# A change to a kernel

A Trainium2 kernel in raw Bass. Each change is traced through the code before it is run; then its result is given, and at the end why.

## The inputs

From the reference program:

~~~python
kernel_name = 'mk_prb_d1_jaxref_r4_c99b77'
~~~

The reference program's inputs, by name, type and shape:

~~~text
L0_attn_hidden_states: float32 [4, 2048, 256]
L0_attn_Wq: float32 [256, 256]
L0_attn_bq: float32 [256]
L0_attn_Wk: float32 [256, 256]
L0_attn_bk: float32 [256]
L0_attn_Wv: float32 [256, 256]
L0_attn_bv: float32 [256]
L0_attn_Wo: float32 [256, 256]
L0_attn_bo: float32 [256]
L0_ffn_wg: float32 [256, 16]
L0_ffn_bg: float32 [16]
L0_ffn_w1: float32 [16, 256, 64]
L0_ffn_b1: float32 [16, 64]
L0_ffn_w2: float32 [16, 64, 256]
L0_ffn_b2: float32 [16, 256]
L0_ffn_gamma: float32 [256]
L0_ffn_beta: float32 [256]
~~~

## The kernel

This version passes the check below. Parts that the changes do not touch are left out, as marked.

~~~python
from contextlib import ExitStack
import concourse.bass as bass
from concourse import mybir
from concourse.alu_op_type import AluOpType as ALU
# ... lines 5 to 10 stand in the diff
P = 128
B, S, D = 4, 2048, 256
H = 16
HD = D // H
E, F = 16, 64
TOPK_TOKENS = S // 2
TOKENS = B * S
TILES = TOKENS // P
BLK = 512
TPB = BLK // P
NBLK = TOKENS // BLK
BPS = S // BLK
ST = S // P
KC = D // P
EP = E // 2
HEADS = B * H
EPS_LN, EPS_GATE = 1e-5, 1e-6
SCALE = float(HD) ** -0.5
PARTS = 3
Q_ORDER = [(0, 3), (1, 2), (2, 1)]
K_ORDER = [(0, 3), (0, 2), (0, 1)]
FEAT = 6 * HD
SHIFT = PARTS
VW = 32
class Chain:
    def __init__(self, eng, sem, base=0):
        self.eng, self.sem, self.base, self.n = eng, sem, base, 0
    def __call__(self, ins):
        self.n += 1
        ins.then_inc(self.sem, 1)
        self.eng.wait_ge(self.sem, self.base + self.n)
def wait_apart(eng, sem, value, passed):
    eng.wait_ge(sem, value)
    eng.sem_inc(passed, 1)
def build(nc, x, wqT, wkT, wvT, woT, bq, bk, bv, bo, wg, bg, w1, b1, w2, b2, gamma, beta, out):
    top = ExitStack()
    with top:
        def sb(name, shape, dt=F32, ctx=top):
            return ctx.enter_context(nc.sbuf_tensor(name, shape, dt))
        def ps(name, shape, ctx):
            return ctx.enter_context(nc.psum_tensor(name, shape, F32))
        def sem(name):
            return top.enter_context(nc.semaphore(name))
# ... lines 54 to 60 stand in the diff
        x_blocks = x.rearrange("(n t p) d -> n p t d", p=P, t=TPB)
# ... lines 62 to 75 stand in the diff
            stats_all = sb("stats_all", [P, TILES, 2], ctx=early)
            minus_half = sb("minus_half", [P, TPB], ctx=early)
            mid = ExitStack()
            with mid:
                wqT_sb = sb("wqT_sb", [P, KC, D], ctx=mid)
                wkT_sb = sb("wkT_sb", [P, KC, D], ctx=mid)
                wvg_sb = sb("wvg_sb", [P, KC, D + E], ctx=mid)
                bg_bc = sb("bg_bc", [P, E], ctx=mid)
                bv_bc = sb("bv_bc", [P, D], ctx=mid)
                bq_col = sb("bq_col", [P, KC], ctx=mid)
                bqs_col = sb("bqs_col", [P, KC], ctx=mid)
                bk_col = sb("bk_col", [P, KC], ctx=mid)
# ... lines 88 to 93 stand in the diff
                with ExitStack() as st:
                    project(nc, sem, lambda *a: sb(*a, ctx=st), lambda *a: ps(*a, ctx=st), locals())
            with ExitStack() as st:
                experts(nc, sem, lambda *a: sb(*a, ctx=st), lambda *a: ps(*a, ctx=st), locals())
        with ExitStack() as st:
            attend(nc, sem, lambda *a: sb(*a, ctx=st), lambda *a: ps(*a, ctx=st), locals())
        with ExitStack() as st:
# ... lines 101 to 120 stand in the diff
        def _(pool):
            pool.memset(t["ident"][:, :], 0.0).then_inc(made, 1)
            pool.memset(t["minus_half"][:, :], -0.5)
# ... lines 124 to 129 stand in the diff
            dve.tensor_tensor(t["shift_bc"][:, :], t["shift_bc"][:, :], t["bo_bc"][:, :], ALU.add)
            dve.tensor_scalar(t["bqs_col"][:, :], t["bq_col"][:, :], SCALE, None, ALU.mult)
def norm(nc, sem, sb, ps, t):
    x_in = [sb(f"x_in{u}", [P, TPB, D]) for u in range(2)]
    xn = [sb(f"xn{u}", [P, TPB, D]) for u in range(2)]
    xT = [sb(f"xT{u}", [P, KC, BLK]) for u in range(2)]
    bn = [sb(f"bn{u}", [P, TPB, 6]) for u in range(2)]
    mv = [sb(f"mv{u}", [P, TPB, 2]) for u in range(2)]
    var = [sb(f"var{u}", [P, TPB]) for u in range(2)]
    rstd = [sb(f"rstd{u}", [P, TPB]) for u in range(2)]
    xT_ps = [ps(f"xT_ps{c}", [P, BLK]) for c in range(KC)]
    vg_ps = ps("vg_ps", [P, TPB, BLK])
    logits, v_all, tok_all, stats = t["logits"], t["v_all"], t["tok_all"], t["stats_all"]
    v_view = v_all[:, :, :, :, :].rearrange("p b h s d -> p b s h d")
    x_loaded = [sem(f"n_x_loaded{u}") for u in range(2)]
    bn_done, mv_done, rstd_done = sem("n_bn"), sem("n_mv"), sem("n_rstd")
    pool_chain = sem("n_pool")
# ... lines 147 to 153 left out
    with nc.Block() as block:
        @block.sync
        def _(sp):
            with sp.Fori(0, NBLK // 2) as i:
                for u in range(2):
                    blk = i * 2 + u
                    sp.wait_ge(xn_done, blk + 1)
                    sp.dma_start(x_in[u][:, :, :], t["x_blocks"][ds(blk, 1)].rearrange("n p t d -> (n p) t d")).then_inc(x_loaded[u], 16)
        @block.vector
        def _(dve):
            dve.sem_inc(xn_done, 2)
            dve.sem_inc(taken, TPB)
            dve.sem_inc(logits_taken, 1)
            def statistics(blk, i, u):
                dve.wait_ge(x_loaded[u], i * 16 + 16)
                dve.wait_ge(rstd_done, blk + 1)
                for k in range(TPB):
                    ins = dve.bn_stats(bn[u][:, k, :], x_in[u][:, k, :])
                ins.then_inc(bn_done, 1)
                wait_apart(dve, bn_done, blk + 1, t["passed"][0])
                for k in range(TPB):
                    ins = dve.bn_aggr(mv[u][:, k, :], bn[u][:, k, :])
                ins.then_inc(mv_done, 1)
            def scale(blk, u):
                dve.wait_ge(rstd_done, blk + 3)
                dve.wait_ge(transposed, blk * 2 + 1)
                for k in range(TPB):
                    ins = dve.tensor_scalar(xn[u][:, k, :], x_in[u][:, k, :], mv[u][:, k, 0:1],
                                            rstd[u][:, k:k + 1], ALU.subtract, ALU.mult)
                ins.then_inc(xn_done, 1)
            def take(blk):
                for k in range(TPB):
                    dve.wait_ge(projected, blk * TPB + k + 1 + 2 * TPB)
                    dve.tensor_tensor(
                        v_view[:, ds(blk // BPS, 1), ds((blk % BPS) * TPB + k, 1), :, :].rearrange("p b s h d -> p (b s h) d"),
                        vg_ps[:, k, 0:D].rearrange("p (h d) -> p h d", h=H),
                        t["bv_bc"][:, :].rearrange("p (h d) -> p h d", h=H), ALU.add).then_inc(taken, 1)
                dve.tensor_tensor(logits[:, ds(blk * TPB, TPB), :], vg_ps[:, :, D:D + E],
                                  t["bg_bc"][:, :].unsqueeze(1).broadcast_to([P, TPB, E]),
                                  ALU.add).then_inc(logits_taken, 1)
# ... lines 194 to 211 left out
        def _(pool):
            pool.sem_inc(rstd_done, 2)
            with pool.Fori(0, NBLK // 2) as i:
                for u in range(2):
                    blk = i * 2 + u
                    wait_apart(pool, mv_done, blk + 1, t["passed"][2])
                    pool.tensor_scalar(var[u][:, :], mv[u][:, :, 1], EPS_LN, None, ALU.add).then_inc(pool_chain, 1)
                    pool.tensor_copy(stats[:, ds(blk * TPB, TPB), 0], mv[u][:, :, 0])
                    pool.wait_ge(pool_chain, blk + 1)
                    pool.tensor_tensor(rstd[u][:, :], var[u][:, :], t["minus_half"][:, :], ALU.pow).then_inc(rstd_done, 1)
# ... lines 222 to 238 left out
        def _(pe):
            pe.sem_inc(transposed, 2)
            pe.sem_inc(projected, 2 * TPB)
            def transpose(blk, u):
                pe.wait_ge(xn_done, blk + 3)
                for c in range(KC):
                    pe.wait_ge(ps_freed, blk * 2 + c + 1)
                    for k in range(TPB):
                        ins = pe.transpose(xT_ps[c][:, k * P:(k + 1) * P], xn[u][:, k, c * P:(c + 1) * P], t["ident"][:, :])
                    ins.then_inc(transposed, 1)
            def project_tokens(blk, u):
                pe.wait_ge(xT_copied, blk * 2 + 2)
                for k in range(TPB):
# ... lines 252 to 254 left out
                    for c in range(KC):
                        ins = pe.matmul(vg_ps[:, k, 0:D + E], xT[u][:, c, k * P:(k + 1) * P], t["wvg_sb"][:, c, :],
# ... lines 257 to 266 left out
def project(nc, sem, sb, ps, t):
    M = 2 * KC
# ... lines 269 to 278 left out
    first = sem("p_first")
    rest_done = sem("p_rest")
    second = sem("p_second")
# ... lines 282 to 285 left out
    masked, mask_stored = sem("p_masked"), sem("p_mask_stored")
    chain = sem("p_chain")
# ... lines 288 to 295 left out
    gt = sb("gt", [B * E, S])
# ... lines 297 to 305 left out
    with nc.Block() as block:
        @block.tensor
        def _(pe):
            def chunks(lo, hi):
                with pe.Fori(lo, hi) as blk:
                    for m in range(M):
                        pe.wait_ge(first, blk * M + m + 1)
                        for c in range(KC):
                            half = m % KC
                            ins = pe.matmul(qk_ps[m][:, :], weights[m][:, c, half * P:(half + 1) * P],
                                            t["tok_all"][:, ds(blk, 1), c * BLK:(c + 1) * BLK].rearrange("p n s -> p (n s)"),
                                            start=(c == 0), stop=(c == KC - 1))
                        ins.then_inc(scored, 1)
            chunks(0, NBLK // 4)
            pe.wait_ge(routed, 1)
            for s in range(ST):
                ins = pe.transpose(route_ps[:, s * P:(s + 1) * P], tmp[:, s * B:(s + 1) * B, :].rearrange("p b e -> p (b e)"),
                                   t["ident"][:, :])
            ins.then_inc(route_t, 1)
            chunks(NBLK // 4, NBLK)
        @block.scalar
        def _(act):
            act.sem_inc(first, M)
            act.wait_ge(shifted, 1)
            act.activation(ex[:, :, :], lg[:, :, :], ACT.Exp).then_inc(exped, 1)
            def take_first(n, m, blk):
# ... lines 332 to 335 left out
                act.activation(parts[m][:, 0, :], qk_ps[m][:, :], ACT.Identity, bias=biases[m][:, m % KC:m % KC + 1],
                               scale=scales[m]).then_inc(first, 1)
            def take_second(n, m):
                act.wait_ge(rest_done, n + 1 + M)
                act.activation(parts[m][:, 1, :], rest[m][:, :], ACT.Copy).then_inc(second, 1)
            take_first(0, 0, 0)
            with act.Fori(0, NBLK - 1) as blk:
                for m in range(M):
                    take_first(blk * M + m + 1, (m + 1) % M, blk + (m + 1) // M)
                    take_second(blk * M + m, m)
            last = (NBLK - 1) * M
            for m in range(M):
                if m + 1 < M:
# ... lines 349 to 357 stand in the diff
            pool.sem_inc(third, M)
            pool.iota(order_i[:, :], pattern=[[-1, E]], base=E, channel_multiplier=0).then_inc(ordered, 1)
            def take_rest(n, m):
                pool.wait_ge(first, n + 1 + M)
                pool.wait_ge(third, n + 1)
                pool.tensor_tensor(rest[m][:, :], f32s[m][:, :], parts[m][:, 0, :], ALU.subtract).then_inc(rest_done, 1)
            def take_third(n, m):
                pool.wait_ge(second, n + 1)
                pool.tensor_tensor(parts[m][:, 2, :], rest[m][:, :], parts[m][:, 1, :], ALU.subtract).then_inc(third, 1)
            take_rest(0, 0)
            with pool.Fori(0, NBLK - 1) as blk:
# ... lines 369 to 371 left out
            last = (NBLK - 1) * M
# ... lines 373 to 377 left out
        def _(sp):
            for m in range(M):
                sp.sem_inc(stored[m], 16)
            with sp.Fori(0, NBLK) as blk:
                for m in range(M):
                    sp.wait_ge(third, blk * M + m + 1 + M)
                    row = (blk // BPS) * D + (m % KC) * P
                    sp.dma_start(targets[m][:, ds(row, P), ds((blk % BPS) * BLK, BLK)].rearrange("r p s -> p r s"),
                                 parts[m][:, :, :]).then_inc(stored[m], 16)
            for m in range(M):
                sp.wait_ge(stored[m], 16 * NBLK + 16)
        @block.vector
        def _(dve):
# ... lines 391 to 393 left out
            dve.tensor_tensor(lg[:, :, :], lg[:, :, :], wide(red), ALU.subtract).then_inc(shifted, 1)
# ... lines 395 to 425 left out
            STEP = 5
            with dve.Fori(0, 31) as i:
                step = Chain(dve, loop_chain, i * STEP)
                step(dve.tensor_scalar(junk, route_ps[:, :], cand[:, :].bitcast(F32), None, ALU.is_ge, ALU.add,
                                       accum_out=count[:, :]))
                step(dve.tensor_scalar(drop[:, :], count[:, :], TOPK_TOKENS - 0.5, -1.0, ALU.is_lt, ALU.mult))
                step(dve.tensor_tensor(drop[:, :], drop[:, :], bit[:, :], ALU.bitwise_and))
                step(dve.tensor_scalar(bit[:, :], bit[:, :], 1, None, ALU.logical_shift_right))
                step(dve.scalar_tensor_tensor(cand[:, :], cand[:, :], drop[:, :], bit[:, :], ALU.bitwise_xor, ALU.bitwise_or))
            bound = cand[:, :].bitcast(F32)
            do(dve.tensor_scalar(gt[:, :], route_ps[:, :], bound, None, ALU.is_gt, ALU.add, accum_out=count[:, :]))
            do(dve.tensor_scalar(need[:, :], count[:, :], -1.0, float(TOPK_TOKENS), ALU.mult, ALU.add))
            do(dve.tensor_scalar(eq[:, :], route_ps[:, :], bound, None, ALU.is_equal))
            do(dve.tensor_tensor_scan(cum[:, :], eq[:, :], eq[:, :], 0.0, ALU.add, ALU.max))
            do(dve.scalar_tensor_tensor(eq[:, :], cum[:, :], need[:, :], eq[:, :], ALU.is_le, ALU.mult))
# ... lines 441 to 454 stand in the diff
    rstd = sb("rstd_z", [P, TPB])
# ... lines 456 to 466 stand in the diff
    bn_done, mv_done, rstd_done, pool_chain = sem("e_bn"), sem("e_mv"), sem("e_rstd"), sem("e_pool")
    dve_chain = sem("e_dve")
    renormed = sem("e_renormed")
    scaled = sem("e_scaled")
    based = sem("e_based")
# ... lines 472 to 601 stand in the diff
    k_feat = [sb(f"k_feat{r}", [FEAT + SHIFT, S], BF16) for r in range(R)]
    prob = [sb(f"prob{r}", [P, S]) for r in range(R)]
    v_head = [sb(f"v_head{r}", [P, ST, VW]) for r in range(R)]
    att = [sb(f"att{r}", [P, BLK]) for r in range(R)]
    half_max = [sb(f"half_max{r}", [P, ST, 2]) for r in range(R)]
    row_max = [sb(f"row_max{r}", [P, ST]) for r in range(R)]
    left = sb("left", [P, ST])
# ... lines 609 to 619 left out
    LOADS = len(Q_ORDER) + len(K_ORDER)
    piece = sem("a_piece")
# ... lines 622 to 637 left out
    PER = 2
# ... lines 639 to 644 left out
    with nc.Block() as block:
        @block.gpsimd
        def _(pool):
# ... lines 648 to 655 left out
            def split_shift(n, r):
# ... lines 657 to 659 left out
                do = Chain(pool, chain_sem, n * LINKS)
# ... lines 661 to 664 left out
                pool.tensor_tensor(shift[:, 2, :], left[:, :], minus_one[:, :], ALU.mult).then_inc(shift_done, 1)
# ... lines 666 to 680 left out
        def _(sp):
            def feed(n, r):
                for parts, feat, order in ((t["q_parts"], q_feat[r], Q_ORDER), (t["k_parts"], k_feat[r], K_ORDER)):
                    at = 0
                    for first, count in order:
                        rows = parts[:, ds(n * HD, HD), :]
                        if parts is t["q_parts"]:
                            src = rows[first:first + 1].broadcast_to([count, HD, S])
                        else:
                            src = rows[first:first + count]
# ... lines 691 to 704 left out
            def step(g, r, more=True):
                put_shift(g + 1, (r + 1) % R)
                if more:
                    sp.wait_ge(scored, (g + 1) * ST * QB)
                    feed(g + R, r)
                put_att(g, r)
# ... lines 711 to 726 left out
        def _(act):
            act.sem_inc(exped, R)
            act.sem_inc(att_read, 1)
            def exps(g, it, r, kt, shift_of=None):
                for qb in range(QB):
# ... lines 732 to 735 left out
                    if qb == 0:
                        act.wait_ge(weighed, g * ST + kt + 1)
                    act.wait_ge(scored, n + 1)
                    act.activation(prob[(c // QB) % R][:, qb * BLK:(qb + 1) * BLK], s_ps[c % R][:, :], ACT.Exp).then_inc(exped, 1)
            def read_shift(n):
                act.wait_ge(shift_turned, n + 1)
                act.activation(shift_t[:, :], shift_ps, ACT.Copy).then_inc(shift_read, 1)
            def collect(g, it, r):
                act.wait_ge(weighed, (g + 1) * ST + 3)
                act.wait_ge(att_out[r], it * 16 + 16)
                act.activation(att[r][:, :], a_ps[:, :], ACT.Copy).then_inc(att_read, 1)
# ... lines 747 to 760 left out
        def _(pe):
            pe.sem_inc(weighed, R)
            def pass1(n, r, p, shift_before=True):
                pe.wait_ge(maxed, n * PAIRS + p + 1)
                if p == TURN_PIECE and shift_before:
                    pe.wait_ge(shift_read, n)
                qt, half = divmod(p, 2)
                for k in range(2):
                    key = half * 2 * BLK + k * BLK
                    ins = pe.matmul(m_ps[p % 2][:, k * BLK:(k + 1) * BLK], q_feat[r][0:FEAT, qt * P:(qt + 1) * P],
                                    k_feat[r][0:FEAT, key:key + BLK], start=True, stop=True)
                ins.then_inc(piece, 1)
            def turn(n, more=True):
                if more:
                    pe.wait_ge(maxed, (n + 1) * PAIRS + TURN_PIECE - 1 + 2)
                wait_apart(pe, shift_done, n + 1, t["passed"][1])
                pe.transpose(shift_ps, shift[:, :, :].rearrange("p k q -> p (k q)"), ident16[:, :]).then_inc(shift_turned, 1)
            def score(g, r, kt, qb):
                n = (g * ST + kt) * QB + qb
                c = (r * ST + kt) * QB + qb
                pe.wait_ge(exped, n + 1)
                pe.matmul(s_ps[c % R][:, :], k_feat[r][:, kt * P:(kt + 1) * P], q_feat[r][:, qb * BLK:(qb + 1) * BLK],
                          start=True, stop=True).then_inc(scored, 1)
            def weigh(g, r, kt):
                if kt == 0:
                    pe.wait_ge(v_ready, g + 1)
                    pe.wait_ge(att_read, g + 1)
                pe.wait_ge(exped, (g * ST + kt) * QB + QB + R)
                for qb in range(QB):
                    ins = pe.matmul(a_ps[qb * VW:(qb + 1) * VW, :], v_head[r][:, kt, :],
                                    prob[(r * ST + kt) % R][:, qb * BLK:(qb + 1) * BLK],
                                    start=(kt == 0), stop=(kt == ST - 1))
# ... lines 793 to 813 stand in the diff
                nr, ar = (r + 1) % R, (r + 2) % R
                for kt in range(1, AFTER):
                    p = EARLY + (kt - 1) * PER
                    pieces = [(g + 1, nr, p + k) for k in range(PER)] if following else []
                    key_tile(g, r, kt, (g, r, kt - 1), pieces)
                if after:
                    wait_fed(r + 2, it)
# ... lines 821 to 827 stand in the diff
                    key_tile(g + 1, nr, 0, (g, r, ST - 1), early[-1])
                else:
                    weigh(g, r, ST - 1)
            pe.wait_ge(consts16, 1)
            wait_fed(0, 0)
            for p in range(PAIRS):
                pass1(0, 0, p, shift_before=False)
# ... lines 835 to 848 left out
        def _(dve):
# ... lines 850 to 852 left out
            dve.sem_inc(maxed, 2)
            def maxima(n, r):
                for p in range(PAIRS):
                    dve.wait_ge(piece, n * PAIRS + p + 1)
# ... lines 857 to 863 left out
            with dve.Fori(1, HEADS // R) as i:
                for r in range(R):
                    maxima(i * R + r, r)
            maxima(HEADS - 1, (HEADS - 1) % R)
            dve.wait_ge(sums_in, 16)
            dve.reciprocal(sums[:, :], sums[:, :]).then_inc(sums_inverted, 1)
def sum_rows(t, half):
    return t["att_dram"].rearrange("n (j r) s -> (n j) r s", r=VW)[half * P:(half + 1) * P, HD, :]
def output(nc, sem, sb, ps, t):
# ... lines 873 to 878 stand in the diff
    loaded = [sem(f"o_loaded{u}") for u in range(2)]
    stored = [sem(f"o_stored{u}") for u in range(2)]
    divided = sem("o_divided")
    projected = sem("o_projected")
    added = sem("o_added")
# ... lines 884 to 889 stand in the diff
            def load(blk, u):
                sp.wait_ge(projected, blk * 2 + 2)
                for c in range(KC):
                    heads, j = ds((blk // BPS) * H + c * (H // KC), H // KC), ds(blk % BPS, 1)
                    sp.dma_start(num[u][:, c, :], sums_at[heads, j, 0:HD, :].rearrange("n j r s -> (n j) r s")).then_inc(loaded[u], 16)
                    sp.dma_start(inv[u][:, c, :], inverses[heads, j, :].broadcast_to([H // KC, HD, BLK])).then_inc(loaded[u], 16)
# ... lines 896 to 907 left out
        def _(dve):
            dve.sem_inc(added, 4)
            def divide(blk, i, u):
                dve.wait_ge(loaded[u], (i + 1) * 64)
                dve.tensor_tensor(num[u][:, :, :], num[u][:, :, :], inv[u][:, :, :], ALU.mult).then_inc(divided, 1)
            def add(blk, i, u):
                dve.wait_ge(stored[u], i * 16 + 16)
                for j in range(2):
                    dve.wait_ge(projected, blk * 2 + j + 5)
                    dve.tensor_tensor(res[u][:, 2 * j:2 * j + 2, :], y_ps[2 * u + j][:, :, :],
                                      t["tok_all"][:, ds(blk, 1), 2 * j * D:(2 * j + 2) * D].rearrange("p n (k d) -> p (n k) d", k=2),
                                      ALU.add).then_inc(added, 1)
# ... lines 920 to 922 left out
            with dve.Fori(0, NBLK // 2 - 1) as i:
                divide(i * 2 + 1, i, 1)
                add(i * 2, i, 0)
                divide(i * 2 + 2, i + 1, 0)
                add(i * 2 + 1, i, 1)
            divide(NBLK - 1, NBLK // 2 - 1, 1)
            add(NBLK - 2, NBLK // 2 - 1, 0)
            add(NBLK - 1, NBLK // 2 - 1, 1)
# ... lines 931 to 936 stand in the diff
                    pe.wait_ge(divided, blk + 1)
                    for j in range(2):
                        pe.wait_ge(added, blk * 2 + j + 1)
# ... lines 940 to 946 stand in the diff
        def _(act):
            for u in range(2):
                act.sem_inc(stored[u], 16)
            with act.Fori(0, NBLK // 2) as i:
                for u in range(2):
                    blk = i * 2 + u
                    act.wait_ge(added, blk * 2 + 6)
                    act.dma_start(t["out_blocks"][ds(blk, 1)].rearrange("n p t d -> (n p) t d"), res[u][:, :, :]).then_inc(stored[u], 16)
            for u in range(2):
                act.wait_ge(stored[u], 16 * (NBLK // 2 + 1))
# ... lines 957 to 980 left out
~~~

## The check

Each version is built for the chip and then run in the instruction-level simulator with its race detector on. The run must end, and the outputs must be finite and agree with the reference within bounds. A version can fail by a data race, a semaphore race, a deadlock, NaN or inf, wrong values, a read of memory that it has not written, or a refusal by the build. The simulator fills memory that was never written with NaN and refuses most reads of bytes that still belong to an earlier tile. The race detector takes semaphore waits and drains, with what follows from them, as order. Queue order serves between TensorE's matmuls and transposes, except in the row-tile case below; on another engine it does not order a compute instruction's write after an earlier compute instruction's read, whatever the distance. It also counts as data races, when nothing orders them, two engines on one PSUM bank and 32-partition quadrant, reads included; two matmuls from different row tiles of one tiling mode into one bank and quadrant; and two Pool instructions in which different Q7 cores both read or both write the same 16 partitions, the cores being counted from each operand's start partition. A wait on an engine's compute instruction covers its earlier compute instructions. Most reads of SBUF or PSUM bytes last written under another tensor's name are refused, padding included.

## Change 1, to the kernel above

~~~diff
--- before.py
+++ after.py
@@ -5,6 +5,7 @@
 F32 = mybir.dt.float32
 BF16 = mybir.dt.bfloat16
 I32 = mybir.dt.int32
+F32R = mybir.dt.float32r
 ACT = mybir.ActivationFunctionType
 AX = mybir.AxisListType
 ds = bass.ds
@@ -54,7 +55,6 @@
         q_parts = nc.dram_tensor("q_parts", [PARTS, B * D, S], BF16).ap()
         k_parts = nc.dram_tensor("k_parts", [PARTS, B * D, S], BF16).ap()
         att_dram = nc.dram_tensor("att_dram", [HEADS, P, BLK], F32).ap()
-        mask_f = nc.dram_tensor("mask_f", [B * E, S], F32).ap()
         mask_b = nc.dram_tensor("mask_b", [B * E, S], BF16).ap()
         inverse_dram = nc.dram_tensor("inverse_dram", [HEADS * BPS, BLK], F32).ap()
         passed = [sem(f"passed_{e}") for e in ("dve", "pe", "pool")]
@@ -62,14 +62,12 @@
         out_blocks = out.rearrange("(n t p) d -> n p t d", p=P, t=TPB)
         tok_all = sb("tok_all", [P, NBLK, KC * BLK])
         v_all = sb("v_all", [P, B, H, ST, HD])
-        woT_sb = sb("woT_sb", [P, KC, D])
         ident = sb("ident", [P, P])
         warm = sb("warm", [P, 1])
         setup_stage = ExitStack()
         early = setup_stage
         with early:
-            w1_sb = sb("w1_sb", [P, KC, E * F], ctx=early)
-            b2_sb = sb("b2_sb", [E, D], ctx=early)
+            b2_rows = sb("b2_rows", [PARTS * E, D], BF16, ctx=early)
             b1_col = sb("b1_col", [P, EP], ctx=early)
             gamma_bc = sb("gamma_bc", [P, D], ctx=early)
             shift_bc = sb("shift_bc", [P, D], ctx=early)
@@ -88,6 +86,9 @@
                 logits = sb("logits", [P, TILES, E], ctx=mid)
                 with ExitStack() as st:
                     bo_bc = sb("bo_bc", [P, D], ctx=st)
+                    b2_sb = sb("b2_sb", [E, D], ctx=st)
+                    b2_left = sb("b2_left", [E, D], ctx=st)
+                    b2_parts = sb("b2_parts", [E, PARTS, D], BF16, ctx=st)
                     setup(nc, sem, locals())
                 with ExitStack() as st:
                     norm(nc, sem, lambda *a: sb(*a, ctx=st), lambda *a: ps(*a, ctx=st), locals())
@@ -101,20 +102,24 @@
             output(nc, sem, lambda *a: sb(*a, ctx=st), lambda *a: ps(*a, ctx=st), locals())
 def setup(nc, sem, t):
     loaded, made, base = sem("setup_loaded"), sem("setup_made"), sem("setup_sum")
+    b2_in, b2_split, b2_chain = sem("setup_b2_in"), sem("setup_b2_split"), sem("setup_b2_chain")
     with nc.Block() as block:
         @block.sync
         def _(sp):
             loads = [(dst, t[w].rearrange("(c p) n -> p c n", p=P)) for w, dst in
                      (("wvT", t["wvg_sb"][:, :, 0:D]), ("wg", t["wvg_sb"][:, :, D:D + E]),
-                      ("wqT", t["wqT_sb"][:, :, :]), ("wkT", t["wkT_sb"][:, :, :]),
-                      ("woT", t["woT_sb"][:, :, :]), ("w1", t["w1_sb"][:, :, :]))]
-            loads.append((t["b2_sb"][:, :], t["b2"]))
+                      ("wqT", t["wqT_sb"][:, :, :]), ("wkT", t["wkT_sb"][:, :, :]))]
             loads += [(t[c][:, :], t[a]) for c, a in (("b1_col", "b1"), ("bq_col", "bq"), ("bk_col", "bk"))]
             loads += [(t[c][:, :], t[a].partition_broadcast(P)) for c, a in
                       (("gamma_bc", "gamma"), ("shift_bc", "beta"), ("bo_bc", "bo"),
                        ("bg_bc", "bg"), ("bv_bc", "bv"))]
+            sp.dma_start(t["b2_sb"][:, :], t["b2"]).then_inc(b2_in, 16)
             for dst, src in loads:
                 sp.dma_start(dst, src).then_inc(loaded, 16)
+            sp.wait_ge(b2_split, 1)
+            for k in range(PARTS):
+                sp.dma_start(t["b2_rows"][k * E:(k + 1) * E, :], t["b2_parts"][:, k, :]).then_inc(b2_in, 16)
+            sp.wait_ge(b2_in, 16 * (PARTS + 1))
             sp.wait_ge(loaded, 16 * len(loads))
             sp.sem_inc(base, 1)
         @block.gpsimd
@@ -124,6 +129,12 @@
             pool.wait_ge(made, 1)
             pool.affine_select(out=t["ident"][:, :], in_=t["ident"][:, :], compare_op=ALU.not_equal,
                                fill=1.0, base=0, pattern=[[-1, P]], channel_multiplier=1)
+            pool.wait_ge(b2_in, 16)
+            chain = Chain(pool, b2_chain)
+            chain(pool.tensor_copy(t["b2_parts"][:, 0, :], t["b2_sb"][:, :]))
+            chain(pool.tensor_tensor(t["b2_left"][:, :], t["b2_sb"][:, :], t["b2_parts"][:, 0, :], ALU.subtract))
+            chain(pool.tensor_copy(t["b2_parts"][:, 1, :], t["b2_left"][:, :]))
+            pool.tensor_tensor(t["b2_parts"][:, 2, :], t["b2_left"][:, :], t["b2_parts"][:, 1, :], ALU.subtract).then_inc(b2_split, 1)
         @block.vector
         def _(dve):
             dve.wait_ge(base, 1)
@@ -349,9 +360,8 @@
                     take_first(last + m + 1, m + 1, NBLK - 1)
                 take_second(last + m, m)
             act.wait_ge(masked, 1)
-            act.dma_start(t["mask_f"], gt[:, :]).then_inc(mask_stored, 16)
             act.dma_start(t["mask_b"], mask16).then_inc(mask_stored, 16)
-            act.wait_ge(mask_stored, 32)
+            act.wait_ge(mask_stored, 16)
         @block.gpsimd
         def _(pool):
             pool.sem_inc(rest_done, M)
@@ -441,14 +451,20 @@
             do(dve.tensor_tensor(gt[:, :], gt[:, :], eq[:, :], ALU.add))
             dve.tensor_copy(mask16, gt[:, :]).then_inc(masked, 1)
 def experts(nc, sem, sb, ps, t):
-    w2_sb = sb("w2_sb", [P, EP, D])
-    w2_loaded = sem("e_w2_loaded")
-    mask_bc = [sb(f"mask_bc{u}", [P, EP, BLK], BF16) for u in range(2)]
-    mask_tok = [sb(f"mask_tok{u}", [E, BLK]) for u in range(2)]
-    x_in = [sb(f"xe_in{u}", [P, TPB, D]) for u in range(2)]
-    z = [sb(f"z{u}", [P, TPB, D]) for u in range(2)]
-    G = 4
-    g = [sb(f"g{r}", [P, BLK]) for r in range(G)]
+    QTR = EP // 4
+    w1_hi = sb("w1_hi", [P, KC, E * F], F32R)
+    w1_lo = sb("w1_lo", [P, KC, E * F], F32R)
+    w2_hi = sb("w2_hi", [P, EP, D], F32R)
+    w2_lo = sb("w2_lo", [P, EP, D], F32R)
+    mask_bc = [sb(f"mask_bc{q}", [P, QTR, BLK], BF16) for q in range(2)]
+    mask_rows = sb("mask_rows", [PARTS * E, BLK], BF16)
+    x_in = sb("xe_in", [P, TPB, D])
+    z = sb("z", [P, TPB, D])
+    xn_hi = [sb(f"xn_hi{u}", [P, KC * BLK], F32R) for u in range(2)]
+    xn_lo = [sb(f"xn_lo{u}", [P, KC * BLK], F32R) for u in range(2)]
+    g = [sb(f"g{r}", [P, BLK]) for r in range(2)]
+    g_hi = [sb(f"g_hi{r}", [P, BLK], F32R) for r in range(2)]
+    g_lo = [sb(f"g_lo{r}", [P, BLK], F32R) for r in range(2)]
     bn = sb("bn_z", [P, TPB, 6])
     mv = sb("mv_z", [P, TPB, 2])
     var = sb("var_z", [P, TPB])
@@ -456,11 +472,24 @@
     h_ps = [ps(f"h_ps{r}", [P, BLK]) for r in range(2)]
     o_ps = [ps(f"o_ps{k}", [P, BLK])[:, 0:D] for k in range(TPB)]
     tok_all, stats = t["tok_all"], t["stats_all"]
-    loaded = [sem(f"e_loaded{u}") for u in range(2)]
-    LOADS = 4
+    AHEAD = 2
+    def xn(blk):
+        return tok_all[:, ds(blk, 1), :].rearrange("p n s -> p (n s)")
+    flat = lambda a: a[:, :, :].rearrange("p k d -> p (k d)")
+    pieces = [[(flat(z), w1_hi[:, 0, :], w1_lo[:, 0, :])],
+              [(flat(x_in), w1_hi[:, 1, :], w1_lo[:, 1, :])],
+              [(g[k][:, :], *(flat(w)[:, k * BLK:(k + 1) * BLK] for w in (w2_hi, w2_lo))) for k in range(2)],
+              [(flat(z), *(flat(w)[:, 2 * BLK:4 * BLK] for w in (w2_hi, w2_lo)))]]
+    piece_in = [sem(f"e_piece_in{k}") for k in range(len(pieces))]
+    piece_rounded, piece_split = sem("e_piece_rounded"), sem("e_piece_split")
+    masks_in = [sem(f"e_masks_in{q}") for q in range(2)]
+    loaded = sem("e_loaded")
+    xn_rounded, xn_split = sem("e_xn_rounded"), sem("e_xn_split")
     hidden = sem("e_hidden")
     gelu = sem("e_gelu")
     gated = sem("e_gated")
+    rounded = sem("e_rounded")
+    split = sem("e_split")
     used = sem("e_used")
     summed = sem("e_summed")
     z_done = sem("e_z")
@@ -472,130 +501,218 @@
     with nc.Block() as block:
         @block.sync
         def _(sp):
-            sp.dma_start(w2_sb[:, :, :], t["w2"].rearrange("(c p) n -> p c n", p=P)).then_inc(w2_loaded, 16)
-            with sp.Fori(0, NBLK // 2) as i:
-                for u in range(2):
-                    blk = i * 2 + u
-                    sp.wait_ge(based, blk + 2)
-                    row, col = (blk // BPS) * E, (blk % BPS) * BLK
-                    for k in range(2):
-                        src = t["mask_b"].rearrange("(b e k) s -> b k e s", b=B, k=2)[ds(blk // BPS, 1), k, :, ds(col, BLK)]
-                        sp.dma_start(mask_bc[u][k * F:(k + 1) * F, :, :],
-                                     src.broadcast_to([F, EP, BLK])).then_inc(loaded[u], 16)
-                    sp.dma_start(mask_tok[u][:, :], t["mask_f"][ds(row, E), ds(col, BLK)]).then_inc(loaded[u], 16)
-                    sp.dma_start(x_in[u][:, :, :], t["x_blocks"][ds(blk, 1)].rearrange("n p t d -> (n p) t d")).then_inc(loaded[u], 16)
+            def masks(blk, q):
+                for k in range(2):
+                    src = t["mask_b"].rearrange("(b e k) s -> b k e s", b=B, k=2)[
+                        ds(blk // BPS, 1), k, q * QTR:(q + 1) * QTR, ds((blk % BPS) * BLK, BLK)]
+                    sp.dma_start(mask_bc[q % 2][k * F:(k + 1) * F, :, :],
+                                 src.broadcast_to([F, QTR, BLK])).then_inc(masks_in[q % 2], 16)
+            def tokens(blk):
+                src = t["mask_b"][ds((blk // BPS) * E, E), ds((blk % BPS) * BLK, BLK)]
+                sp.dma_start(mask_rows[:, :], src.unsqueeze(0).broadcast_to([PARTS, E, BLK])).then_inc(loaded, 16)
+                sp.dma_start(x_in[:, :, :], t["x_blocks"][ds(blk, 1)].rearrange("n p t d -> (n p) t d")).then_inc(loaded, 16)
+            w1_rows = t["w1"].rearrange("(c p) n -> c p n", p=P)
+            w2_rows = t["w2"].rearrange("(c p) n -> p c n", p=P)
+            sp.dma_start(flat(z), w1_rows[0]).then_inc(piece_in[0], 16)
+            sp.dma_start(flat(x_in), w1_rows[1]).then_inc(piece_in[1], 16)
+            for k in range(2):
+                sp.dma_start(g[k][:, :].rearrange("p (c n) -> p c n", c=2), w2_rows[:, 2 * k:2 * k + 2, :]).then_inc(piece_in[2], 16)
+            masks(0, 0)
+            sp.wait_ge(piece_split, 1)
+            sp.dma_start(z[:, :, :], w2_rows[:, 4:8, :]).then_inc(piece_in[3], 16)
+            masks(0, 1)
+            sp.wait_ge(piece_split, 2)
+            tokens(0)
+            def step(blk, following=True):
+                for q in range(4):
+                    if q < 2 or following:
+                        sp.wait_ge(gated, blk * EP + (q + 1) * QTR)
+                        masks(blk + q // 2, (q + 2) % 4)
+                    if q == 1 and not (isinstance(blk, int) and blk == 0):
+                        sp.wait_ge(based, blk + 2)
+                        tokens(blk)
+            step(0)
+            with sp.Fori(1, NBLK - 1) as blk:
+                step(blk)
+            step(NBLK - 1, following=False)
         @block.tensor
         def _(pe):
-            pe.sem_inc(used, G)
-            pe.wait_ge(w2_loaded, 16)
-            def hide(blk, e):
+            pe.sem_inc(used, 2)
+            def hide(blk, u, e):
                 n = blk * EP + e
+                if e == 0:
+                    pe.wait_ge(xn_split, blk + 1)
                 pe.wait_ge(gelu, n + 1)
+                pair = slice(e * P, (e + 1) * P)
                 for c in range(KC):
-                    ins = pe.matmul(h_ps[e % 2][:, :], t["w1_sb"][:, c, e * P:(e + 1) * P],
-                                    tok_all[:, ds(blk, 1), c * BLK:(c + 1) * BLK].rearrange("p n s -> p (n s)"),
-                                    start=(c == 0), stop=(c == KC - 1))
+                    col = slice(c * BLK, (c + 1) * BLK)
+                    hi, lo = xn_hi[u][:, col], xn_lo[u][:, col]
+                    for k, (w, v) in enumerate(((w1_hi[:, c, pair], hi), (w1_hi[:, c, pair], lo), (w1_lo[:, c, pair], hi))):
+                        ins = pe.matmul(h_ps[e % 2][:, :], w, v, start=(c == 0 and k == 0), stop=(c == KC - 1 and k == 2))
                 ins.then_inc(hidden, 1)
-            def unhide(blk, e):
-                pe.wait_ge(gated, blk * EP + e + 1)
+            def unhide(blk, u, e):
+                pe.wait_ge(piece_split, 3 + e // 4)
+                pe.wait_ge(split, blk * EP + e + 3)
                 for k in range(TPB):
                     if e == 0:
                         pe.wait_ge(z_done, blk * TPB + k + 1)
-                    ins = pe.matmul(o_ps[k], g[e % G][:, k * P:(k + 1) * P], w2_sb[:, e, :],
-                                    start=(e == 0), stop=False)
+                    hi, lo = (part[:, k * P:(k + 1) * P] for part in (g_hi[e % 2], g_lo[e % 2]))
+                    for m, (v, w) in enumerate(((hi, w2_hi), (hi, w2_lo), (lo, w2_hi))):
+                        ins = pe.matmul(o_ps[k], v, w[:, e, :], start=(e == 0 and m == 0), stop=False)
                 ins.then_inc(used, 1)
-            with pe.Fori(0, NBLK // 2) as i:
+            def block_step(blk, u, following=True):
+                for e in range(EP):
+                    if e + AHEAD < EP:
+                        hide(blk, u, e + AHEAD)
+                    elif following:
+                        hide(blk + 1, 1 - u, e + AHEAD - EP)
+                    unhide(blk, u, e)
+                pe.wait_ge(loaded, (blk + 1) * 32)
+                for k in range(TPB):
+                    pe.matmul(o_ps[k], mask_rows[:, k * P:(k + 1) * P], t["b2_rows"][:, :],
+                              start=False, stop=True).then_inc(summed, 1)
+            pe.wait_ge(piece_split, 2)
+            for e in range(AHEAD):
+                hide(0, 0, e)
+            with pe.Fori(0, NBLK // 2 - 1) as i:
                 for u in range(2):
-                    blk = i * 2 + u
-                    hide(blk, 0)
-                    for e in range(EP):
-                        if e + 1 < EP:
-                            hide(blk, e + 1)
-                        unhide(blk, e)
-                    pe.wait_ge(loaded[u], (i + 1) * 16 * LOADS)
-                    for k in range(TPB):
-                        pe.matmul(o_ps[k], mask_tok[u][:, k * P:(k + 1) * P], t["b2_sb"][:, :],
-                                  start=False, stop=True).then_inc(summed, 1)
+                    block_step(i * 2 + u, u)
+            for u in range(2):
+                block_step(NBLK - 2 + u, u, following=(u == 0))
         @block.scalar
         def _(act):
             act.activation(t["warm"][:, :], t["ident"][:, 0:1], ACT.Gelu)
             act.sem_inc(gelu, 2)
-            with act.Fori(0, NBLK) as blk:
+            act.sem_inc(split, 2)
+            def round_xn(blk, u):
+                act.activation(xn_hi[u][:, :], xn(blk), ACT.Copy).then_inc(xn_rounded, 1)
+            def hidden_units(blk, e):
+                n = blk * EP + e
+                act.wait_ge(hidden, n + 1)
+                act.wait_ge(split, n + 1)
+                act.activation(g[e % 2][:, :], h_ps[e % 2][:, :], ACT.Gelu, bias=t["b1_col"][:, e:e + 1]).then_inc(gelu, 1)
+                act.wait_ge(gated, n + 1)
+                act.wait_ge(used, n + 1)
+                act.activation(g_hi[e % 2][:, :], g[e % 2][:, :], ACT.Copy).then_inc(rounded, 1)
+            def block_step(blk, u, following=True):
                 for e in range(EP):
-                    n = blk * EP + e
-                    act.wait_ge(hidden, n + 1)
-                    act.wait_ge(used, n + 1)
-                    act.activation(g[e % G][:, :], h_ps[e % 2][:, :], ACT.Gelu, bias=t["b1_col"][:, e:e + 1]).then_inc(gelu, 1)
+                    hidden_units(blk, e)
+                    if following and e == 1:
+                        act.wait_ge(hidden, blk * EP)
+                        round_xn(blk + 1, 1 - u)
+            round_xn(0, 0)
+            for k, piece in enumerate(pieces):
+                act.wait_ge(piece_in[k], 16 * len(piece))
+                for src, hi, lo in piece:
+                    ins = act.activation(hi, src, ACT.Copy)
+                ins.then_inc(piece_rounded, 1)
+            act.wait_ge(piece_split, 3)
+            block_step(0, 0)
+            with act.Fori(0, NBLK // 2 - 1) as i:
+                for u in range(2):
+                    block_step(i * 2 + 1 + u, 1 - u)
+            block_step(NBLK - 1, 1, following=False)
         @block.vector
         def _(dve):
             dve.sem_inc(z_done, TPB)
-            def start_block(i, u, blk):
-                dve.wait_ge(loaded[u], (i + 1) * 16 * LOADS)
-            def gate(blk, u, e):
-                n = blk * EP + e
-                dve.wait_ge(gelu, n + 3)
-                dve.tensor_tensor(g[e % G][:, :], g[e % G][:, :], mask_bc[u][:, e, :], ALU.mult).then_inc(gated, 1)
-            def renormalise(blk, u):
+            def gate(blk, e):
+                q = e // QTR
+                if e % QTR == 0:
+                    dve.wait_ge(masks_in[q % 2], (blk * 2 + q // 2 + 1) * 32)
+                dve.wait_ge(gelu, blk * EP + e + 3)
+                dve.tensor_tensor(g[e % 2][:, :], g[e % 2][:, :], mask_bc[q % 2][:, e % QTR, :], ALU.mult).then_inc(gated, 1)
+            def renormalise(blk):
+                dve.wait_ge(loaded, (blk + 1) * 32)
                 for k in range(TPB):
                     st = stats[:, ds(blk * TPB + k, 1), :].rearrange("p n s -> p (n s)")
-                    ins = dve.tensor_scalar(z[u][:, k, :], x_in[u][:, k, :], st[:, 0:1], st[:, 1:2], ALU.subtract, ALU.mult)
-                return ins
-            def add_sum(blk, u):
+                    ins = dve.tensor_scalar(z[:, k, :], x_in[:, k, :], st[:, 0:1], st[:, 1:2], ALU.subtract, ALU.mult)
+                ins.then_inc(renormed, 1)
+            def add_sum(blk):
+                dve.wait_ge(renormed, blk + 1)
                 for k in range(TPB):
                     dve.wait_ge(summed, blk * TPB + k + 1)
-                    dve.tensor_tensor(z[u][:, k, :], z[u][:, k, :], o_ps[k], ALU.add).then_inc(z_done, 1)
-            def statistics(blk, u):
+                    dve.tensor_tensor(z[:, k, :], z[:, k, :], o_ps[k], ALU.add).then_inc(z_done, 1)
+            def statistics(blk):
                 dve.wait_ge(z_done, blk * TPB + 2 * TPB)
                 for k in range(TPB):
-                    ins = dve.bn_stats(bn[:, k, :], z[u][:, k, :])
+                    ins = dve.bn_stats(bn[:, k, :], z[:, k, :])
                 ins.then_inc(bn_done, 1)
                 wait_apart(dve, bn_done, blk + 1, t["passed"][0])
                 for k in range(TPB):
                     ins = dve.bn_aggr(mv[:, k, :], bn[:, k, :])
                 ins.then_inc(mv_done, 1)
-            def scale(blk, u):
+            def scale(blk):
                 chain = Chain(dve, dve_chain, blk)
                 dve.wait_ge(rstd_done, blk + 1)
                 for k in range(TPB):
-                    ins = dve.tensor_scalar(z[u][:, k, :], z[u][:, k, :], mv[:, k, 0:1], rstd[:, k:k + 1], ALU.subtract, ALU.mult)
+                    ins = dve.tensor_scalar(z[:, k, :], z[:, k, :], mv[:, k, 0:1], rstd[:, k:k + 1], ALU.subtract, ALU.mult)
                 chain(ins)
-                dve.tensor_tensor(z[u][:, :, :], z[u][:, :, :], t["gamma_bc"][:, :].unsqueeze(1).broadcast_to([P, TPB, D]),
+                dve.tensor_tensor(z[:, :, :], z[:, :, :], t["gamma_bc"][:, :].unsqueeze(1).broadcast_to([P, TPB, D]),
                                   ALU.mult).then_inc(scaled, 1)
-            def gates(blk, i, u, last):
-                start_block(i, u, blk)
+            def gates(blk, last=True):
                 for e in range(EP):
-                    gate(blk, u, e)
+                    gate(blk, e)
                     if last and e == 0:
-                        statistics(blk - 1, 1 - u)
-                    if last and e == 3:
-                        scale(blk - 1, 1 - u)
-                if last:
-                    dve.wait_ge(based, blk + 2)
-                renormalise(blk, u).then_inc(renormed, 1)
-                dve.wait_ge(renormed, blk + 1)
-                add_sum(blk, u)
-            gates(0, 0, 0, False)
-            with dve.Fori(0, NBLK // 2 - 1) as i:
-                gates(i * 2 + 1, i, 1, True)
-                gates(i * 2 + 2, i + 1, 0, True)
-            gates(NBLK - 1, NBLK // 2 - 1, 1, True)
-            statistics(NBLK - 1, 1)
-            scale(NBLK - 1, 1)
+                        statistics(blk - 1)
+                    if last and e == 1:
+                        scale(blk - 1)
+                    if e == 6:
+                        renormalise(blk)
+                add_sum(blk)
+            for k, piece in enumerate(pieces):
+                dve.wait_ge(piece_rounded, k + 1)
+                for src, hi, lo in piece:
+                    ins = dve.tensor_tensor(lo, src, hi.bitcast(F32), ALU.subtract)
+                ins.then_inc(piece_split, 1)
+            dve.wait_ge(piece_split, 4)
+            gates(0, last=False)
+            with dve.Fori(1, NBLK) as blk:
+                gates(blk)
+            statistics(NBLK - 1)
+            scale(NBLK - 1)
         @block.gpsimd
         def _(pool):
-            pool.sem_inc(based, 3)
-            with pool.Fori(0, NBLK // 2) as i:
+            pool.sem_inc(based, 2)
+            def split_xn(blk, u):
+                pool.wait_ge(xn_rounded, blk + 1)
+                pool.tensor_tensor(xn_lo[u][:, :], xn(blk), xn_hi[u][:, :].bitcast(F32), ALU.subtract).then_inc(xn_split, 1)
+            def split_units(blk, e):
+                n = blk * EP + e
+                pool.wait_ge(rounded, n + 1)
+                pool.tensor_tensor(g_lo[e % 2][:, :], g[e % 2][:, :], g_hi[e % 2][:, :].bitcast(F32), ALU.subtract).then_inc(split, 1)
+            def invert(blk):
+                chain = Chain(pool, pool_chain, blk * 2)
+                wait_apart(pool, mv_done, blk + 1, t["passed"][2])
+                chain(pool.tensor_scalar(var[:, :], mv[:, :, 1], EPS_LN, None, ALU.add))
+                pool.tensor_tensor(rstd[:, :], var[:, :], t["minus_half"][:, :], ALU.pow).then_inc(rstd_done, 1)
+            def add_shift(blk):
+                chain = Chain(pool, pool_chain, blk * 2 + 1)
+                chain(pool.tensor_tensor(x_in[:, :, :], x_in[:, :, :],
+                                         t["shift_bc"][:, :].unsqueeze(1).broadcast_to([P, TPB, D]), ALU.add))
+            def finish(blk):
+                pool.wait_ge(scaled, blk + 1)
+                pool.tensor_tensor(tok_all[:, ds(blk, 1), :].rearrange("p n (k d) -> p (n k) d", k=TPB),
+                                   z[:, :, :], x_in[:, :, :], ALU.add).then_inc(based, 1)
+            def block_step(blk, u, last=True, following=True):
+                for e in range(EP):
+                    split_units(blk, e)
+                    if last and e == 0:
+                        invert(blk - 1)
+                    if last and e == 1:
+                        add_shift(blk - 1)
+                    if last and e == 2:
+                        finish(blk - 1)
+                    if following and e == 4:
+                        split_xn(blk + 1, 1 - u)
+            split_xn(0, 0)
+            block_step(0, 0, last=False)
+            with pool.Fori(0, NBLK // 2 - 1) as i:
                 for u in range(2):
-                    blk = i * 2 + u
-                    chain = Chain(pool, pool_chain, blk * 2)
-                    wait_apart(pool, mv_done, blk + 1, t["passed"][2])
-                    chain(pool.tensor_scalar(var[:, :], mv[:, :, 1], EPS_LN, None, ALU.add))
-                    pool.tensor_tensor(rstd[:, :], var[:, :], t["minus_half"][:, :], ALU.pow).then_inc(rstd_done, 1)
-                    chain(pool.tensor_tensor(x_in[u][:, :, :], x_in[u][:, :, :],
-                                             t["shift_bc"][:, :].unsqueeze(1).broadcast_to([P, TPB, D]), ALU.add))
-                    pool.wait_ge(scaled, blk + 1)
-                    pool.tensor_tensor(tok_all[:, ds(blk, 1), :].rearrange("p n (k d) -> p (n k) d", k=TPB),
-                                       z[u][:, :, :], x_in[u][:, :, :], ALU.add).then_inc(based, 1)
+                    block_step(i * 2 + 1 + u, 1 - u)
+            block_step(NBLK - 1, 1, following=False)
+            invert(NBLK - 1)
+            add_shift(NBLK - 1)
+            finish(NBLK - 1)
 def attend(nc, sem, sb, ps, t):
     R = 3
     q_feat = [sb(f"q_feat{r}", [FEAT + SHIFT, S], BF16) for r in range(R)]
@@ -793,21 +910,16 @@
                 ins.then_inc(weighed, 1)
             def wait_fed(r, it):
                 pe.wait_ge(fed[r % R], (it + r // R + 1) * 16 * LOADS)
-            def key_tile(g, r, kt, last, pieces, late=False, between=lambda: None):
-                first, second = [lambda p=p: pass1(*p) for p in pieces] or [lambda: None] * 2
+            def key_tile(g, r, kt, last, pieces, between=lambda: None):
                 score(g, r, kt, 0)
-                if not late:
-                    first()
-                score(g, r, kt, 1)
-                if late:
-                    first()
-                else:
-                    second()
-                score(g, r, kt, 2)
+                for qb, p in enumerate(pieces):
+                    pass1(*p)
+                    score(g, r, kt, qb + 1)
+                if not pieces:
+                    score(g, r, kt, 1)
+                    score(g, r, kt, 2)
                 if last is not None:
                     weigh(*last)
-                if late:
-                    second()
                 between()
                 score(g, r, kt, 3)
             def step(g, r, it, following=True, after=True):
@@ -821,7 +933,7 @@
                 early = [[(g + 2, ar, j * PER + k) for k in range(PER)] if after else [] for j in range(EARLY // PER)]
                 for j, kt in enumerate(range(AFTER, ST)):
                     turns = following and kt == TURN_AT - 1
-                    key_tile(g, r, kt, (g, r, kt - 1), early[j], late=False,
+                    key_tile(g, r, kt, (g, r, kt - 1), early[j],
                              **({"between": lambda: turn(g + 1, after)} if turns else {}))
                 if following:
                     pe.wait_ge(shift_in, (g + 2) * 16)
@@ -873,6 +985,8 @@
     num = [sb(f"num{u}", [P, KC, BLK]) for u in range(2)]
     inv = [sb(f"inv{u}", [P, KC, BLK]) for u in range(2)]
     sums = sb("sums2", [P, BLK])
+    woT_sb = sb("woT_sb", [P, KC, D])
+    weights_in = sem("o_weights_in")
     sums_in, sums_inverted = sem("o_sums_in"), sem("o_sums_inverted")
     res = [sb(f"res{u}", [P, TPB, D]) for u in range(2)]
     y_ps = [ps(f"y_ps{j}", [P, 2, D]) for j in range(4)]
@@ -884,6 +998,7 @@
     with nc.Block() as block:
         @block.sync
         def _(sp):
+            sp.dma_start(woT_sb[:, :, :], t["woT"].rearrange("(c p) n -> p c n", p=P)).then_inc(weights_in, 16)
             sp.dma_start(sums[:, :], sum_rows(t, 1)).then_inc(sums_in, 16)
             sums_at = t["att_dram"].rearrange("n (j r) s -> n j r s", j=BPS)
             inverses = t["inverse_dram"].rearrange("(n j) s -> n j s", j=BPS)
@@ -931,6 +1046,7 @@
         @block.tensor
         def _(pe):
             pe.sem_inc(projected, 4)
+            pe.wait_ge(weights_in, 16)
             with pe.Fori(0, NBLK // 2) as i:
                 for u in range(2):
                     blk = i * 2 + u
@@ -940,7 +1056,7 @@
                         for k in range(2):
                             tok = (2 * j + k) * P
                             for c in range(KC):
-                                ins = pe.matmul(y_ps[2 * u + j][:, k, :], num[u][:, c, tok:tok + P], t["woT_sb"][:, c, :],
+                                ins = pe.matmul(y_ps[2 * u + j][:, k, :], num[u][:, c, tok:tok + P], woT_sb[:, c, :],
                                                 start=(c == 0), stop=(c == KC - 1))
                         ins.then_inc(projected, 1)
         @block.scalar
~~~

### Trace

1. Hunks in order.
   - The `F32R` name is added. DRAM `mask_f` goes. `woT_sb` moves to `output`, and `w1_sb` goes.
   - `b2_sb` moves to the setup stage with `b2_left` and `b2_parts`. `b2_rows` (48×256 BF16) joins `early`.
   - `setup` drops the woT/w1 loads and adds `b2_in`, `b2_split`, `b2_chain`.
   - `project` stores only `mask_b`, waiting for 16.
   - `experts` is rewritten: hi/lo F32R operands, single `x_in` and `z`, quarter masks, `g`/`g_hi`/`g_lo` pairs, new semaphores.
   - `attend` simplifies `key_tile`.
   - `output` loads `woT_sb` under `weights_in`.

2. Setup. The first DMA brings `b2_in` to 16, and Pool waits for 16. `Chain` separates hi, left and mid. The third part increments `b2_split`, and only then does SP issue three DMAs, ending at 64, which SP awaits. No later increment can meet the 16 wait early, since the other three follow `b2_split`. `b2_rows` row k*16+e is written under its own name before `experts`. The Pool operands start at partition 0 on 16 partitions, which is legal. Closed.

3. Space in `experts`, in bytes per partition.
   - Persistent: 65536+65536 (`tok_all`, `v_all`), 512 `ident`, 32 `warm`, 512 `b2_rows`, 32 `b1_col`, 1024+1024 gamma and shift, 512 stats, 32 `minus_half` = 134752.
   - Stage: weights 4×8192 = 32768, masks 4096, rows 1024, `x_in` and `z` 8192, xn hi/lo 16384, g sets 12288, small tiles about 192 = 74944.
   - The total is 209696 against about 208 KiB usable per the Trainium skill's SBUF page. It fits. PSUM holds 2+4 banks.

4. Weight pieces. `z` holds w1 chunk 0 (1024 columns), `x_in` chunk 1, g[0..1] hold w2 chunks 0–3, and `z` again holds chunks 4–7. Is `z` reloaded too soon? SP waits `piece_split` 1, which follows DVE's subtraction, which follows ACT's `piece_rounded`. `tokens(0)` overwrites `x_in` after `piece_split` 2. ACT's first Gelu into `g` follows `piece_split` 3. `renormalise(0)` follows DVE's own wait for 4. `piece_in[2]` gets 32 and the wait is 16*len(piece)=32. PE `unhide` waits 3+e//4, matching chunks 0–3 and 4–7. All closed.

5. The unit pipeline, n = blk*8+e. `split` and `used` start at 2, `gelu` at 2.
   - n=0: PE hide waits `gelu` 1. Gelu fires at `hidden` 1, gate at `gelu` 3, the copy at `gated` 1 and `used` 1, Pool at `rounded` 1, unhide at `split` 3.
   - n=2: Gelu rewrites g[0] after `split` 3, so Pool's read of n=0 is over, and with it ACT's copy through `rounded`. The copy rewrites g_hi[0] after `used` 3, so unhide(0) is done. g_lo[0] inherits that through `rounded`.
   - n=127 is the same.
   - Deadlock? PE issues hide(n+2) needing gelu(n), then unhide(n) needing split(n). Neither depends on later PE work. No cycle.

6. `split` is incremented by ACT (`act.sem_inc(split, 2)`) and then by Pool. Can a wait be met by either? Pool's first increment needs `rounded`, issued by ACT after its own `sem_inc`, so the increments have one order. PE's first threshold, 3, needs both. Closed as far as the printed lines go.

7. xn buffers. `round_xn(blk+1, 1-u)` waits `hidden` blk*8, so all hides of blk-1, the last readers of that slot, are done. For blk 0 the threshold is 0 and slot 1 is fresh. Pool's earlier read of `xn_hi` preceded those hides through `xn_split`. PE's hide(blk+1, 0) at e=6 waits `xn_split` blk+2; Pool supplies it after split_units 4, which does not need e=6. `finish` overwrites `tok_all[blk]` only after that block's hides and ACT's read, through `scaled`.

8. Masks. `masks(0,0)` and `masks(0,1)` preload. step(blk) waits `gated` blk*8+2, +4, +6, +8 and loads (blk,2), (blk,3), (blk+1,0), (blk+1,1). DVE waits for 32*(2*blk+q//2+1): block 0 uses 32 then 64 per buffer, and block 15 ends at 31*32 and 32*32. Each refill follows the gate that read the buffer, and by then its wait has passed, so counts do not mix.

9. Tokens and the tail. `based` starts at 2, and `tokens(blk)` waits blk+2, hence finish(blk-1). That frees `x_in` and `z`. It also frees `mask_rows`, because finish follows `scaled`, `z_done` and all four `summed`. `loaded` reaches 32*(blk+1) with both DMAs counted, and the next pair cannot start before both waiters passed. Is there a cycle around renormalise(blk) after gate 6? Its load needs finish(blk-1), at Pool e=2, which needs scale at DVE e=1 and invert at Pool e=0. Each needs only earlier gates. Block 15: `based` 17, then the trailing invert, add_shift and finish match DVE's trailing calls.

10. Hazards on DVE and Pool. `renormed` orders z before `add_sum`; `z_done` orders `bn_stats`; `dve_chain` orders the gamma product. `pool_chain` counts 2*blk+1 and 2*blk+2. `x_in` in-place addition follows `mv_done`, later on DVE than renormalise. `var`, `rstd`, `bn` and `mv` reuse runs through `rstd_done` and the next `mv_done`.

11. Matmuls. Each fp32r pair has both operands F32R, N is 512 or 256 in one bank. The 48-row BF16 bias product uses start=False into the same group; its row tile starts at 0 like the others. Only lo·lo is dropped, so accuracy stays close to fp32. `first_mm` is set once per bank group (e=0, m=0). DVE reads `o_ps[k]` after `summed` k, and PE rewrites it after `z_done`. The Trainium skill does not say whether an F32R output of Pool or VectorE is refused; the operands are 4-byte SBUF tiles.

12. The rest. In `key_tile` with two pieces the order stays score0, pass, score1, pass, score2, weigh, score3, as with `late=False`; empty lists give the same scores. `woT_sb` is waited at 16 before its first use. The 48-row DMA has a 3-D source and 2-D destination with equal counts, as `inv` already does.

13. Nothing found fails. The riskiest access is Pool's and ACT's reuse of `g` and `g_hi` with two slots, closed by `act.wait_ge(split, n + 1)` and `act.wait_ge(used, n + 1)`. The forecast is a pass, with residual doubt about F32R acceptance by the build and the `split` semaphore with two incrementers.

Verdict before the run: it passes the check (chance of passing: 75 in 100).

### Result

The version passed the check.

## Why change 1 passed

A near version failed with a data race:

~~~text
RaceCondition: Single-core race (core 0)
WRITE(g0) without proper synchronization with prior op READ(g0) which is DVE instruction #469, but this WRITE is only synchronized with DVE instructions through #468.
Prior Instruction I-2440 : DVE TensorTensor wait:S[e_piece_rounded]>=3 out=[dt.float32r@w2_lo_set:[[2048, 128], [1, 512]]] in=[dt.float32@g0_set:[[512, 128], [1, 512]], dt.float32@w2_hi_set:[[2048, 128], [1, 512]]] op=AluOpType.subtract 
[cut]
~~~

From that version to this one:

~~~diff
--- before.py
+++ after.py
@@ -607,4 +607,5 @@
                     ins = act.activation(hi, src, ACT.Copy)
                 ins.then_inc(piece_rounded, 1)
+            act.wait_ge(piece_split, 3)
             block_step(0, 0)
             with act.Fori(0, NBLK // 2 - 1) as i:
@@ -664,4 +665,5 @@
                     ins = dve.tensor_tensor(lo, src, hi.bitcast(F32), ALU.subtract)
                 ins.then_inc(piece_split, 1)
+            dve.wait_ge(piece_split, 4)
             gates(0, last=False)
             with dve.Fori(1, NBLK) as blk:
~~~

The weak point is staging. SP loads w2 row chunks 0 to 3 into `g[0]` and `g[1]`, which later hold the hidden units. DVE reads them in `dve.tensor_tensor(lo, src, hi.bitcast(F32), ALU.subtract)`, and ACT's first two Gelus overwrite them. The Gelu's own waits do not cover that read. `act.wait_ge(hidden, n + 1)` leads to PE's `pe.wait_ge(piece_split, 2)`, which covers only the two w1 pieces. `act.wait_ge(split, n + 1)` is already met by the starting 2.

`act.wait_ge(piece_split, 3)` before `block_step(0, 0)` closes it, because the third increment follows both subtractions that read `g`.

The near version lacked it. Its message names I-2440, the DVE subtraction reading `g0` for `w2_lo`, as #469, with the write synchronised only through #468. That fits an order reaching `piece_split` 2. The part of the message shown does not name the writer; by the code the first write of `g[0]` after the staging is the Gelu, since `gate` waits for it.

The second restored line, `dve.wait_ge(piece_split, 4)`, orders DVE's later write of `z` after its last staging read of `z`. Queue order alone would not serve there, but by the printed waits the line is a second cover: `renormalise(0)` comes after a `gelu` wait whose Gelu follows `act.wait_ge(gated, n + 1)`, and a wait on a gate covers DVE's earlier staging reads. A version without that line alone was not run. The page rule that engines meet only through semaphores supports the first hazard; the simulator's pass settles nothing about the chip.

The trace in hindsight. Step 4 decided it: it states that ACT's first Gelu into `g` follows `piece_split` 3 and that `renormalise(0)` follows the wait for 4, the two lines the near version lacked. Step 13 instead names the slot reuse of `g` and `g_hi` as riskiest.

Step 10 is false for `mv` alone in "`bn` and `mv` reuse runs through `rstd_done` and the next `mv_done`": `scale` reads `mv` after `rstd_done`, and the first wait that covers that read before the next `bn_aggr` is the `dve_chain` one in `chain(ins)`. For `bn` the step holds, since its reader `bn_aggr` is covered through `mv_done` and `rstd_done`.

The space sum recounts to 134752 + 74944 = 209696 bytes. The result settles the open doubts of steps 6 and 11: the build accepted the F32R outputs, and the two incrementers of `split` raised no semaphore race.

To carry over. When working buffers double as staging for weights, check that the first working write waits on the last staging read, and not merely on a semaphore chain that reaches an earlier staging piece.
